# A change to a kernel

A Trainium2 kernel in raw Bass. Each change is traced through the code before it is run; then its result is given, and at the end why.

## The inputs

From the reference program:

~~~python
kernel_name = 'mk_sandwich_d1_jaxref_r8_4e29d8'
~~~

The reference program's inputs, by name, type and shape:

~~~text
L0_attn_x: float32 [16, 512, 128]
L0_attn_ln_w: float32 [4, 128]
L0_attn_ln_b: float32 [4, 128]
L0_attn_log_dt: float32 [4, 128]
L0_attn_A_re_log: float32 [4, 128, 32]
L0_attn_A_im: float32 [4, 128, 32]
L0_attn_C_re: float32 [4, 128, 32]
L0_attn_C_im: float32 [4, 128, 32]
L0_attn_D_skip: float32 [4, 128]
L0_attn_W_out: float32 [4, 256, 128]
L0_attn_b_out: float32 [4, 256]
L0_ffn_w1: float32 [8, 512, 128]
L0_ffn_w2: float32 [8, 128, 256]
L0_ffn_router_w: float32 [8, 128]
~~~

## The kernel

This version passes the check below. Parts that the changes do not touch are left out, as marked.

~~~python
import concourse.bass as bass
from concourse import mybir
from contextlib import ExitStack
P = 128
NL, H, N = 4, 128, 32
B, L = 16, 512
J = L // P
TILES = J * B
CHUNK = 16
CHUNKS = TILES // CHUNK
PART = 8
NORMS = TILES // PART
# ... lines 13 to 18 left out
E, I = 8, 256
# ... lines 20 to 22 left out
MOST_CHOICE = max(n for _, n in CHOICES)
DENSE = (3, 14, 15)
DENSE_CHOICES = [CHOICE_OF[q] for q in DENSE]
SEGMENTS = ((0, 12), (16, 20), (36, 20))
SEGS = len(SEGMENTS)
MOST = max(n for _, n in SEGMENTS)
XP = 2 * P
XTS = [(2 * P * tiles + E * (XP - 1)) // XP for _, tiles in SEGMENTS]
FIRSTS = [sum(XTS[:g]) for g in range(SEGS)]
EXPERT_TILES = sum(XTS)
MOST_X = max(XTS)
UNROLL = 4
RING = 4
DENSE_PAIRS = 2 * len(DENSE)
DENSE_STEPS = E * DENSE_PAIRS
H_AT = {q: q + 4 for q in range(QUADS)}
H_AT[14], H_AT[15] = 17, 18
COPY_LAG = 11
CHOOSE_AT, COUNT_AT, PLACE_AT = (14, 20, 25), (15, 21), (16, 22)
LAST_STEPS = QUADS + COPY_LAG
IN_QUADS = 27
AT_LOGITS = 3
NA, NB = 16, 32
GROUP = 4
GROUPS = H // GROUP
SLOTS = 12
TOEP_SLOTS = SLOTS + 3
WORK_SLOTS = 8
Z2_BY_DVE = 2
GATHERED = [q for q in range(QUADS) if q not in DENSE]
# ... lines 53 to 58 stand in the diff
F32 = mybir.dt.float32
F16 = mybir.dt.float16
BF16 = mybir.dt.bfloat16
I32 = mybir.dt.int32
U32 = mybir.dt.uint32
ALU = mybir.AluOpType
ACT = mybir.ActivationFunctionType
AX = mybir.AxisListType
TWO_PI = 6.283185307179586
TWO_PI_HI = 6.28125
TWO_PI_LO = TWO_PI - TWO_PI_HI
Z_SCALE = 1024.0
K_SCALE = 8192.0
W_SCALE = 256.0
ROUND = 12582912.0
ROOT_SEED = 1597463007.0
PI = 3.1415925
TURN = 6.283185
class Steps:
    def __init__(self, eng, sem, base=0):
        self.eng, self.sem, self.base, self.n = eng, sem, base, 0
    def done(self, ins):
        ins.then_inc(self.sem, 1)
        self.n += 1
    def after(self):
        self.eng.wait_ge(self.sem, self.base + self.n)
EARLY = 4
LATE = 4
BEFORE = 2 * E * len([q for q in DENSE if 4 * q < SEGMENTS[1][0]])
AFTER = BEFORE + EXPERT_TILES
# ... lines 89 to 152 left out
def build(nc, x, a_re_log, a_im, c_re, c_im, log_dt, d_skip, ln_w, ln_b, w_out, b_rows, w1, w2, router, out):
# ... lines 154 to 157 left out
    with ctx:
# ... lines 159 to 166 left out
        toep = sb("toep", [P, SLOTS, GROUP, L])
# ... lines 168 to 170 left out
        y_conv = zbuf[:, :].rearrange("p (q g c t) -> p q g c t", g=GROUPS, c=GROUP, t=4)
# ... lines 172 to 187 left out
        toep_last = sb("toep_last", [P, GROUP, L])
# ... lines 189 to 215 left out
        sm = sb("sm", [P, 16, H])
        d_row = glu_work[:].rearrange("p a b n -> p (a b n)").rearrange("p (h b) -> p h b", h=H)
        d_sel = sb("d_sel", [P, NL, NA])
        iota = sb("iota", [P, NB])
        def big(buf, at, n):
            return buf[:, at:at + H * n].rearrange("p (h n) -> p h n", h=H)
        q_re = big(zbuf, 0, NB)
        q_im = big(zbuf, H * NB, NB)
        ybuf_flat = toep[:, WORK_SLOTS:SLOTS].rearrange("p s g l -> p (s g l)")
        cp_re = big(ybuf_flat, 0, NA)
        cp_im = big(ybuf_flat, H * NA, NA)
        q_ang = big(ybuf_flat, 2 * H * NA, NB)
        q_mag = big(toep_flat, 4 * H * NA, NB)
        p_ang = big(toep_flat, 0, NA)
        p_cnt = big(toep_flat, H * NA, NA)
        p_mag = big(toep_flat, 2 * H * NA, NA)
        p_sin = big(toep_flat, 3 * H * NA, NA)
        cp_blk = toep_flat[:, 6 * H * NA:8 * H * NA].rearrange("p (s k c l a) -> p s k c l a", s=2, k=2, c=16, l=NL)
        k_sb = q_ang[0:NL * NA].bitcast(F16).rearrange("p h (b k) -> p h b k", k=2)
# ... lines 235 to 250 left out
        def part(n, *dims):
# ... lines 252 to 254 left out
        w1_16 = part(E * 2 * I).bitcast(F16).rearrange("p (k e n) -> p k e n", k=2, e=E)
        w2_all = part(E * 2 * H)
        tiles_in_out = part(E // 2 * 2 * I)
# ... lines 258 to 263 left out
        equal, left = (part(MOST_CHOICE * E).rearrange("p (t e) -> p t e", e=E) for _ in range(2))
        found = part(MOST_CHOICE).rearrange("p (t o) -> p t o", o=1)
        logits = part(TILES * E).rearrange("p (t e) -> p t e", e=E)
        top = part(2 * TILES).rearrange("p (k t) -> p k t", k=2)
        total = part(TILES)
        z2T = part(1024).rearrange("p (s n) -> p s n", s=2)
        x_tile = tiles_in_out[:, 0:RING * 2 * H].rearrange("p (s t h) -> p s t h", s=RING, t=2)
        y_tile = tiles_in_out[:, RING * 2 * H:2 * RING * 2 * H].rearrange("p (s n) -> p s n", s=RING)
        xT = part(RING * XP).bitcast(F16).rearrange("p (s n) -> p s n", s=RING)
        tile_work = glu_work[:].rearrange("p a b n -> p (a b n)").rearrange("p (s n) -> p s n", n=I // P * XP)
        gate_act, inner = tile_work[:, 0:2], tile_work[:, 2:6]
        slot = part(2 * TILES).bitcast(U32).rearrange("p (k t) -> p k t", k=2)
        eps_of = part(TILES)
        slot_f = part(2 * MOST).rearrange("p (k t) -> p k t", k=2)
        hot_of = part(2 * MOST_CHOICE * E).rearrange("p (k t e) -> p k t e", k=2, e=E)
        place = part(MOST * E).rearrange("p (t e) -> p t e", e=E)
        n_tiles, ends, base = (part(E) for _ in range(3))
        past = part(MOST_X * E).rearrange("p (i e) -> p i e", e=E)
        owner_f = part(MOST_X)
        at[0] = -(-at[0] // 4) * 4
        owner_of = part(EXPERT_TILES).bitcast(I32)
        mask = part(MOST_CHOICE * E // 2).bitcast(BF16).rearrange("p (t e) -> p t e", e=E)
        below = part(P // 2).bitcast(BF16)
        all_ones = part(P // 2).bitcast(BF16)
        xT_dense = part(DENSE_PAIRS * XP).bitcast(F16).rearrange("p (s n) -> p s n", s=DENSE_PAIRS)
        dense_sum = part(4 * len(DENSE) * H).rearrange("p (t h) -> p t h", h=H)
        dense_lead, dense_gate = (part(4 * len(DENSE) * E).rearrange("p (t e) -> p t e", e=E) for _ in range(2))
        tile_no = part(MOST_X)
        ones8 = part(E)
        rank = part(E)
        assert at[0] <= WORK_SLOTS * GROUP * L, at[0]
# ... lines 295 to 303 left out
        s_x, s_par, s_wts, s_scale = sem("x_loaded"), sem("par_loaded"), sem("weights_loaded"), sem("scale_rows_loaded")
        s_const, s_iota, s_sel = sem("const_ready"), sem("iota_ready"), sem("sel_ready")
        s_dve, s_lay_dve = sem("dve_steps"), sem("layer_dve_steps")
# ... lines 307 to 315 left out
        s_pmag_done, s_qmag_done = sem("p_mag_done"), sem("q_mag_done")
        s_qcyc, s_ptrig, s_qtrig = sem("q_cycles"), sem("p_trig"), sem("q_trig")
        s_cp, s_qready, s_dpad = sem("cp_ready"), sem("q_ready"), sem("dpad_ready")
        s_blk, s_kps, s_ksb = sem("blk_staged"), sem("kernel_psum"), sem("kernel_evacuated")
# ... lines 320 to 326 left out
        s_kd, s_kz = [sem(f"kernels_stored{kg}") for kg in range(H // 16)], sem("pad_stored")
        s_var, s_rstd = sem("ln_var"), sem("ln_rstd")
        s_toep = [sem(f"toep_loaded{s}") for s in range(TOEP_SLOTS)]
# ... lines 330 to 353 left out
        glu16 = glu_work.rearrange("p a b n -> p (a b n)").bitcast(F16).rearrange("p (s g l k) -> p s g l k", s=2, g=GROUP, k=2)
        def toep_slot(g):
            s = g % TOEP_SLOTS
# ... lines 357 to 361 left out
        def _(sp):
# ... lines 363 to 373 left out
            sp.dma_start(hres[:, :, :], x).then_inc(s_x, 16)
            sp.dma_start(lnb[:, :], ln_b).then_inc(s_wts, 16)
            sp.dma_start(w_cur[:, :], bass.AP(ln_w.tensor, 0, [[0, P], [1, H]])).then_inc(s_w_in, 16)
            sp.dma_start(router_sb[:, :], router).then_inc(s_wts, 16)
            sp.wait_ge(s_const, 1)
            sp.dma_start(kd[:, :, 0:KPAD, :].rearrange("l h k i -> h l (k i)"),
                         zeros.bitcast(F16)).then_inc(s_kz, 16)
            for g in range(SEGS):
                sp.dma_start(z_sorted[g][:, :].rearrange("(p n k) h -> p n (k h)", p=P, k=4),
                             ln_tmp[:, 0:4, :].rearrange("p a h -> p (a h)").unsqueeze(1)
                             .to_broadcast([P, (XTS[g] + XTS[g] % 2) * XP // P // 4, 4 * H])).then_inc(s_fill, 16)
            def load_group(layer, g):
                s = g % TOEP_SLOTS
                if g == TOEP_SLOTS:
                    sp.wait_ge(s_z, (layer + 1) * QUADS)
                    sp.dma_start(k_row, bass.AP(kd, layer * (H * KROW * 2) + KPAD * 2, [[KROW * 2, P], [1, 2 * L]])
                                 .bitcast(F32)).then_inc(s_k_row, 16)
                    sp.dma_start(wo, bass.AP(w_out.tensor, layer * (2 * H), [[NL * 2 * H, P], [1, 2 * H]])).then_inc(s_wo_in, 16)
                    sp.dma_start(b_rest[0], bass.AP(b_rows.tensor, layer * (2 * H), [[0, 3], [1, 2 * H]])).then_inc(s_brow, 16)
                last_user = g - TOEP_SLOTS if g >= TOEP_SLOTS else max(range(s, GROUPS, TOEP_SLOTS)) - GROUPS
                if SLOTS <= g < SLOTS + 2 and not (isinstance(layer, int) and layer == 0):
                    sp.wait_ge(s_hadd, layer * QUADS)
                    if g == SLOTS:
                        sp.dma_start(w_cur[:, :], bass.AP(ln_w.tensor, layer * H, [[0, P], [1, H]])).then_inc(s_w_in, 16)
                elif g >= TOEP_SLOTS or not (isinstance(layer, int) and layer == 0):
                    sp.wait_ge(s_conv, layer * GROUPS + (GROUPS + last_user + 1))
                first = KPAD - (P - 1)
                src = bass.AP(kd, layer * (H * KROW * 2) + (g * GROUP * KROW + first) * 2,
                              [[2, P], [KROW * 2, GROUP], [1, 2 * L]])
                sp.dma_start(toep_slot(g).rearrange("p g l k -> p g (l k)"), src).then_inc(s_toep[s], 16)
            def load_kernels(layer, groups=range(GROUPS)):
# ... lines 405 to 411 stand in the diff
                    sp.dma_start(kd[layer, kg * 16:(kg + 1) * 16, KPAD:KROW, :].rearrange("h (a b) k -> a h (b k)", b=NB),
                                 k_sb[layer * NA:(layer + 1) * NA, kg * 16:(kg + 1) * 16].rearrange("p h b k -> p h (b k)")
                                 ).then_inc(s_kd[kg], 16)
                for g in early.get(kg, ()):
                    if g == 0:
# ... lines 417 to 425 stand in the diff
            sp.wait_ge(s_bu, NL)
            sp.wait_ge(s_wo, 2 * NL)
            sp.dma_start(stage[0], w1[:, 0:E // 2, :]).then_inc(s_ew[0], 16)
            last_in_ybuf = max(g for g in range(GROUPS) if WORK_SLOTS <= g % TOEP_SLOTS < SLOTS)
            sp.wait_ge(s_conv, GROUPS + (NL - 1) * GROUPS + last_in_ybuf + 1)
            sp.dma_start(ybuf[:, :, :], x).then_inc(s_x2, 16)
            sp.wait_ge(s_conv, GROUPS + NL * GROUPS)
            sp.dma_start(stage[1], w1[:, E // 2:E, :]).then_inc(s_ew[1], 16)
            sp.dma_start(w2_all, w2.rearrange("p e c n -> p (e c n)")).then_inc(s_ew[2], 16)
            def rows(buf, n):
                return buf[n * XP:(n + 1) * XP, :].rearrange("(p t) h -> p (t h)", t=2)
            def load(n):
                g = [n >= first for first in FIRSTS].count(True) - 1
                if n == FIRSTS[g]:
                    sp.wait_ge(s_scat[g], 16 * 2 * SEGMENTS[g][1])
                if n >= RING:
                    sp.wait_ge(s_xT, n - RING + 1)
                sp.dma_start(x_tile[:, n % RING].rearrange("p t h -> p (t h)"),
                             rows(z_sorted[g], n - FIRSTS[g])).then_inc(s_xt[n % RING], 16)
            def store(n):
                g = [n >= first for first in FIRSTS].count(True) - 1
                sp.wait_ge(s_yout, n // 2 + 1)
                sp.dma_start(rows(y_sorted[g], n - FIRSTS[g]), y_tile[:, n % RING, :]).then_inc(s_yt[n % RING], 16)
            sp.wait_ge(s_wlo, 2)
            LAG = 12
            for n in range(0, EXPERT_TILES + LAG + 1, 2):
                for tile in (n, n + 1):
                    if tile < EXPERT_TILES:
                        load(tile)
# ... lines 455 to 457 left out
            for i, q in enumerate(NORM_ORDER):
                tiles = slice(4 * q, 4 * q + 4)
# ... lines 460 to 463 left out
        def _(pool):
            nc.gpsimd.memset(ln_tmp[:, 0:4, :], 0.0).then_inc(s_const, 1)
            nc.gpsimd.iota(iota[:, 0:NB], pattern=[[1, NB]], base=0, channel_multiplier=0,
# ... lines 467 to 474 left out
            for layer in range(NL):
                rows = slice(layer * N, (layer + 1) * N)
# ... lines 477 to 490 left out
            def moments_of(steps, quads, stats, sums, diff, m2, s_in):
                n = len(quads) * 4
                first = quads[0] % 4 * 4
                at = slice(first, first + n)
                mean_u, rstd_u, shift_u = (tiles_of(buf, quads) for buf in (mean_of, rstd_of, shift_of))
                steps.done(G.tensor_tensor(sums[:, at, :], stats[:, at, 1:3], stats[:, at, 4:6], ALU.add))
                steps.done(G.tensor_tensor(diff[:, at], stats[:, at, 1], stats[:, at, 4], ALU.subtract))
# ... lines 498 to 507 left out
            def weigh(layer):
                pool.wait_ge(s_w_in, (layer + 1) * 16)
                for g in range(GROUPS - 2):
                    pool.wait_ge(s_y, 4 + layer * GROUPS + g + 1)
                    y = y_conv[:, :, g]
                    w = w_cur[:, g * GROUP:(g + 1) * GROUP].unsqueeze(1).unsqueeze(3).to_broadcast([P, QUADS, GROUP, 4])
# ... lines 514 to 522 left out
            pool.wait_ge(s_conv, GROUPS + NL * GROUPS)
# ... lines 524 to 595 left out
        def _(act):
# ... lines 597 to 599 left out
            A(sm[:, 2, :], par[:, 0, :], ACT.Exp).then_inc(s_exp1, 1)
            act.wait_ge(s_small, 1)
            A(sm[:, 3, :], sm[:, 1, :], ACT.Tanh, scale=0.5).then_inc(s_exp1, 1)
            for a in range(NA):
                A(p_mag[:, :, a], sm[:, 1, :], ACT.Exp, scale=float(NB * a)).then_inc(s_pmag_done, 1)
            for b in range(NB):
                A(q_mag[:, :, b], sm[:, 1, :], ACT.Exp, scale=float(b)).then_inc(s_qmag_done, 1)
            act.wait_ge(s_iota, 2)
            act.wait_ge(s_pcyc, 1)
            A(sm[:, 5, :], sm[:, 4, :], ACT.Sin).then_inc(s_e2, 1)
            A(sm[:, 6, :], sm[:, 4, :], ACT.Sin, scale=0.5).then_inc(s_e2, 1)
            A(sm[:, 7, :], sm[:, 4, :], ACT.Abs).then_inc(s_act, 1)
            act.wait_ge(s_pcyc, 2)
            A(p_sin, p_ang, ACT.Sin, scale=-TURN).then_inc(s_ptrig, 1)
            act.wait_ge(s_act, 1)
            A(sm[:, 8, :], sm[:, 7, :], ACT.Sin, bias=half_pi[:, 0:1], scale=-1.0).then_inc(s_e2, 1)
            act.wait_ge(s_ptrig, 1)
            A(p_ang, p_ang, ACT.Abs).then_inc(s_act, 1)
            act.wait_ge(s_act, 2)
            A(p_cnt, p_ang, ACT.Sin, bias=half_pi[:, 0:1], scale=-TURN).then_inc(s_ptrig, 1)
            act.wait_ge(s_qcyc, 1)
            A(q_im, q_ang, ACT.Sin, scale=TURN).then_inc(s_qtrig, 1)
            act.wait_ge(s_qtrig, 1)
            A(q_ang, q_ang, ACT.Abs).then_inc(s_act, 1)
            act.wait_ge(s_act, 3)
            A(q_re, q_ang, ACT.Sin, bias=half_pi[:, 0:1], scale=-TURN).then_inc(s_qtrig, 1)
            def block(g):
                act.wait_ge(s_kps, g + 1)
                for layer in range(NL):
                    rows = slice(layer * N, (layer + 1) * N)
# ... lines 630 to 638 stand in the diff
            act.wait_ge(s_pwT, 1)
            A(unscale[:, :], bank[3][:, 0:P:N], ACT.Copy).then_inc(s_unscale, 1)
            act.wait_ge(s_unscale, 1)
            def normalize(q, base, unit, by_dve):
                act.wait_ge(s_norm_in, unit)
                if q >= len(norm_bufs):
                    act.wait_ge(s_z, base * QUADS + q - len(norm_bufs) + 1)
                rstd_q, shift_q = tiles_of(rstd_of, [q]), tiles_of(shift_of, [q])
                for k in range(4 - by_dve):
                    A(norm_bufs[q % len(norm_bufs)][:, :, k], hres[:, q * 4 + k, :], ACT.Identity,
                      scale=rstd_q[:, k:k + 1], bias=shift_q[:, k:k + 1]).then_inc(s_norm, 1)
            def high_part(q, base, norms, norms_dve, scale=2.0 * Z_SCALE):
                act.wait_ge(s_norm, norms)
                act.wait_ge(s_norm_dve, norms_dve)
                A(z_conv[:, q, :, :, 0], norm_bufs[q % len(norm_bufs)], ACT.Copy, scale=scale).then_inc(s_z1, 1)
            act.wait_ge(s_kz, 16)
            act.wait_ge(s_fill, 16 * SEGS)
            FIRST = 4 - FIRST_DVE_TILES
            for q in range(QUADS + 1):
                if q < QUADS:
                    normalize(q, 0, q // 4 + 1, FIRST_DVE_TILES)
                if q > 0:
                    high_part(q - 1, 0, q * FIRST, q * FIRST_DVE_TILES, 1.0)
            def in_place(quads):
                for q in quads:
                    act.wait_ge(s_h_in, q // 4 + 1)
                    act.wait_ge(s_norm, (q + 1) * FIRST)
                    act.wait_ge(s_norm_dve, (q + 1) * FIRST_DVE_TILES)
                    rstd_q, shift_q = tiles_of(rstd_h, [q]), tiles_of(shift_h, [q])
                    for k in range(4):
                        tile = hres[:, q * 4 + k, :]
                        A(tile, tile, ACT.Identity, scale=rstd_q[:, k:k + 1], bias=shift_q[:, k:k + 1]).then_inc(s_h, 1)
            def in_conv(layer):
# ... lines 672 to 676 left out
                A(y_bias.rearrange("p j h t -> p (j h) t"), bank[4].unsqueeze(2).to_broadcast([P, J * H, 4]), ACT.Copy).then_inc(s_yb, 1)
                act.wait_ge(s_wo_in, (layer + 1) * 16)
                for half, scale in ((0, 0.5), (1, 1.0)):
                    cols = slice(half * H, (half + 1) * H)
# ... lines 681 to 719 left out
            def high_weights(i):
                act.wait_ge(s_ew[i], 16)
                if i == 0:
                    act.wait_ge(s_conv, GROUPS + NL * GROUPS)
# ... lines 724 to 741 left out
            def z2T_copy(q):
                act.wait_ge(s_z2T, q + 1)
                if q in DENSE:
                    pairs = slice(2 * DENSE.index(q), 2 * DENSE.index(q) + 2)
# ... lines 746 to 802 left out
                woven(s)
            def root(i):
                first, n = NORM_GROUPS[i]
                act.wait_ge(s_var, 2 * CHUNKS + i + 1)
                A(all_tiles(rstd_of)[:, first:first + n], y_var[:, first:first + n], ACT.Sqrt).then_inc(s_root, 1)
            def last_normalize(q):
                i = [first <= 4 * q < first + n for first, n in NORM_GROUPS].index(True)
                act.wait_ge(s_last_in, i + 1)
                for t in range(4 * q, 4 * q + 4):
                    y1 = y_of(0, t)[:, 0, :]
                    A(y1, y1, ACT.Identity, scale=all_tiles(rstd_of)[:, t:t + 1],
                      bias=all_tiles(shift_of)[:, t:t + 1]).then_inc(s_last, 1)
            def woven(s):
                if s.at == EXP_AT:
                    exponentials()
                for q in NORM_ORDER:
                    if s.turn is None and NORM_AT[q] == s.at:
                        last_normalize(q)
                for i in range(len(NORM_GROUPS)):
                    if s.turn is None and ROOT_AT[i] == s.at:
                        root(i)
            cycles(act, cycle, TURNS_WOVEN, LAST_CYCLE)
        @block.tensor
        def _(pe):
            MM = nc.tensor.matmul
            pe.wait_ge(s_same, NL)
            pe.wait_ge(s_bound_in, 1)
            MM(bank[2][:, 0:H], same_layer, sm[:, 0, :], start=True, stop=True).then_inc(s_bound, 1)
            pe.wait_ge(s_pw, 1)
            pe.wait_ge(s_sel, 5)
# ... lines 833 to 840 stand in the diff
                    MM(bank[s][0:NL * NA, :], d_sel[:, :, :].rearrange("p l a -> p (l a)"),
                       d_row[:, bass.ds((g2 * 2 + s) * 16, 16), :], start=True, stop=False)
                    for c in range(16):
                        for k, q in ((0, q_re), (1, q_im)):
                            last = MM(bank[s][0:NL * NA, c * NB:(c + 1) * NB],
                                      cp_blk[:, s, k, c, :, :].rearrange("p l a -> p (l a)"),
                                      q[:, bass.ds((g2 * 2 + s) * 16 + c, 1), :].rearrange("p a b -> p (a b)"),
                                      start=False, stop=(c == 15 and k == 1))
                    last.then_inc(s_kps, 1)
            pe.wait_ge(s_ones, 1)
            pe.sem_inc(s_conv, GROUPS)
            pe.wait_ge(s_wts, 16 * 2)
            def convolve(layer):
                pe.wait_ge(s_z, (layer + 1) * QUADS)
                for g in range(GROUPS):
                    users = len(range(g % TOEP_SLOTS, GROUPS, TOEP_SLOTS))
                    pe.wait_ge(s_toep[g % TOEP_SLOTS], (layer * users + g // TOEP_SLOTS + 1) * 16)
                    pe.wait_ge(s_y, layer * GROUPS + g + 1)
                    for c in range(GROUP):
                        dst = bank[g % 4][:, :].rearrange("p (c q n) -> p c q n", c=GROUP, n=8)[:, c]
                        for d in range(J):
                            for k in range(2):
                                last = MM(dst[:, d * (B // 4):, :], toep_slot(g)[:, c, d * P:(d + 1) * P, k],
                                          z_conv[:, 0:QUADS - d * (B // 4), g * GROUP + c].rearrange("p q t k -> p q (t k)"),
                                          start=(d == 0 and k == 0), stop=(d == J - 1 and k == 1))
                    last.then_inc(s_conv, 1)
                    if g == TURN_GROUP:
                        pe.wait_ge(s_k_sum, layer + 1)
                        for j in range(J):
                            last = nc.tensor.transpose(bank[4][:, j * P:(j + 1) * P], k_sum[:, j * P:(j + 1) * P], ident[:, :])
                        last.then_inc(s_yb_ps, 1)
                pe.wait_ge(s_yfull, (layer + 1) * GROUPS)
                pe.wait_ge(s_wo, 2 * (layer + 1))
                pe.wait_ge(s_bu, layer + 1)
            def glu_parts(layer):
# ... lines 876 to 882 left out
                def weights(q):
                    pe.wait_ge(s_glu, layer * QUADS + q + 1)
                    b = bu_cur[:, :].unsqueeze(1).to_broadcast([3, 2, 2 * H])
# ... lines 886 to 922 left out
            def count(c):
# ... lines 924 to 931 left out
                for t in range(n - 1):
                    MM(ranks[:, (t + 1) * E:].rearrange("p (t e) -> p t e", e=E), all_ones,
                       mask[:, skip + t:skip + t + 1, :].to_broadcast([P, n - 1 - t, E]), start=False, stop=(t == n - 2))
# ... lines 935 to 970 left out
            def weights_at(s, at, n):
                e = expert_of(s)
                return slice(e + at, e + at + n) if s.dense else bass.ds(e + at, n)
# ... lines 974 to 1021 left out
        def _(dve):
# ... lines 1023 to 1027 left out
            def turn_off(out, ang, cnt):
                st.done(TS(cnt, ang, 1.0 / TWO_PI, ROUND, ALU.mult, ALU.add))
                st.after()
                st.done(TS(cnt, cnt, ROUND, None, ALU.subtract))
# ... lines 1032 to 1036 left out
            def part_of_turn(ang, cnt, unit, n):
                st.done(TT(ang, over(unit, n), iota[:, 0:n].unsqueeze(1).to_broadcast([P, H, n]), ALU.mult))
# ... lines 1039 to 1041 left out
                return STT(ang, cnt, ROUND, ang, ALU.subtract, ALU.subtract)
            def over(v, n):
                return v.unsqueeze(2).to_broadcast([P, H, n])
            def first_moments(c):
                mean_c, var_c = mean_of[:, c], var[:, :]
                for k in range(CHUNK):
                    st.done(V.bn_stats(stats[:, k, :], hres[:, c * CHUNK + k, :]))
                st.after()
                st.done(TT(mean_c, stats[:, :, 1], stats[:, :, 4], ALU.add))
                st.done(TT(diff[:, :], stats[:, :, 1], stats[:, :, 4], ALU.subtract))
                st.done(TT(m2[:, :], stats[:, :, 2], stats[:, :, 5], ALU.add))
                st.after()
                st.done(TS(mean_c, mean_c, 0.5, None, ALU.mult))
                st.done(STT(diff[:, :], diff[:, :], 0.25, diff[:, :], ALU.mult, ALU.mult))
                st.done(TS(m2[:, :], m2[:, :], 1.0 / H, None, ALU.mult))
                st.after()
                st.done(TT(var_c, m2[:, :], diff[:, :], ALU.add))
                st.after()
                TS(var_z[:, c], var_c, (1.0 + EPS) / Z_SCALE ** 2, EPS ** 2 / Z_SCALE ** 2, ALU.mult, ALU.add).then_inc(s_var, 1)
                TS(var_h[:, c], var_c, EPS, None, ALU.add).then_inc(s_var, 1)
            def first_shifts(c):
                dve.wait_ge(s_rstd, 2 * c + 1)
                STT(shift_of[:, c], mean_of[:, c], -1.0, rstd_of[:, c], ALU.mult, ALU.mult).then_inc(s_norm_in, 1)
                dve.wait_ge(s_rstd, 2 * c + 2)
                STT(shift_h[:, c], mean_of[:, c], -1.0, rstd_h[:, c], ALU.mult, ALU.mult).then_inc(s_h_in, 1)
            st.done(V.memset(d_row, 0.0))
            dve.wait_ge(s_exp1, 2)
            STT(sm[:, 1, :], sm[:, 2, :], -1.0, sm[:, 0, :], ALU.mult, ALU.mult).then_inc(s_small, 1)
            st.done(TT(sm[:, 9, :], par[:, 2, :], sm[:, 0, :], ALU.mult))
            st.after()
            turn_off(sm[:, 11, :], sm[:, 9, :], sm[:, 10, :])
            TS(sm[:, 4, :], sm[:, 11, :], PI, -PI, ALU.min, ALU.max).then_inc(s_pcyc, 1)
            st.done(TS(sm[:, 14, :], sm[:, 11, :], 1.0 / TWO_PI, None, ALU.mult))
            st.done(TS(sm[:, 12, :], sm[:, 11, :], float(NB), None, ALU.mult))
            st.after()
            turn_off(sm[:, 13, :], sm[:, 12, :], sm[:, 10, :])
            st.done(TS(sm[:, 15, :], sm[:, 13, :], 1.0 / TWO_PI, None, ALU.mult))
            st.after()
# ... lines 1080 to 1087 stand in the diff
            dve.wait_ge(s_e2, 3)
            st.done(TS(sm[:, 10, :], t, -1.0, 1.0, ALU.mult, ALU.add))
            st.after()
            st.done(V.reciprocal(sm[:, 10, :], sm[:, 10, :]))
            st.after()
            st.done(STT(sm[:, 11, :], t, 2.0, sm[:, 10, :], ALU.mult, ALU.mult))
            st.done(STT(sm[:, 14, :], sin_h, -2.0, sin_h, ALU.mult, ALU.mult))
            st.after()
            st.done(TT(e_re, sm[:, 11, :], cos_y, ALU.mult))
            st.done(STT(e_im, sm[:, 11, :], 1.0, sin_y, ALU.add, ALU.mult))
            st.after()
            st.done(TT(e_re, e_re, sm[:, 14, :], ALU.add))
            st.after()
            st.done(STT(sm[:, 14, :], e_re, -1.0, sm[:, 2, :], ALU.mult, ALU.mult))
            st.done(TT(sm[:, 15, :], e_im, aim, ALU.mult))
            st.done(STT(sm[:, 10, :], e_im, -1.0, sm[:, 2, :], ALU.mult, ALU.mult))
            st.done(TT(sm[:, 11, :], e_re, aim, ALU.mult))
            st.done(TT(sm[:, 7, :], sm[:, 2, :], sm[:, 2, :], ALU.mult))
            st.done(TT(sm[:, 4, :], aim, aim, ALU.mult))
            st.after()
            st.done(TT(sm[:, 14, :], sm[:, 14, :], sm[:, 15, :], ALU.add))
            st.done(TT(sm[:, 10, :], sm[:, 10, :], sm[:, 11, :], ALU.subtract))
            st.done(TT(sm[:, 7, :], sm[:, 7, :], sm[:, 4, :], ALU.add))
            st.after()
            st.done(V.reciprocal(sm[:, 7, :], sm[:, 7, :]))
            st.after()
            st.done(STT(sm[:, 14, :], sm[:, 14, :], 2.0, sm[:, 7, :], ALU.mult, ALU.mult))
            st.done(STT(sm[:, 10, :], sm[:, 10, :], 2.0, sm[:, 7, :], ALU.mult, ALU.mult))
            st.after()
            st.done(TT(sm[:, 11, :], par[:, 3, :], sm[:, 14, :], ALU.mult))
            st.done(TT(sm[:, 12, :], par[:, 4, :], sm[:, 10, :], ALU.mult))
            st.done(TT(sm[:, 13, :], par[:, 3, :], sm[:, 10, :], ALU.mult))
            st.done(TT(sm[:, 15, :], par[:, 4, :], sm[:, 14, :], ALU.mult))
            st.after()
            st.done(TT(sm[:, 11, :], sm[:, 11, :], sm[:, 12, :], ALU.subtract))
            st.done(TT(sm[:, 13, :], sm[:, 13, :], sm[:, 15, :], ALU.add))
            st.after()
            def magnitude(out, a):
                return TS(out.bitcast(U32), a.bitcast(U32), 0x7FFFFFFF, None, ALU.bitwise_and)
            def power(out, a):
                return TS(out.bitcast(U32), a.bitcast(U32), 0x7F800000, None, ALU.bitwise_and)
            dve.wait_ge(s_scale, 16 * NL)
            st.done(magnitude(sm[:, 14, :], sm[:, 11, :]))
            st.done(magnitude(sm[:, 15, :], sm[:, 13, :]))
            st.done(magnitude(sm[:, 10, :], par[:, 7, :]))
            st.after()
            TT(sm[:, 0, :], sm[:, 14, :], sm[:, 15, :], ALU.add).then_inc(s_bound_in, 1)
            dve.wait_ge(s_bound, 1)
            st.done(TT(sm[:, 10, :], bank[2][:, 0:H], sm[:, 10, :], ALU.add))
            st.after()
            st.done(TS(sm[:, 10, :], sm[:, 10, :], 1e-30, None, ALU.max))
            st.after()
            st.done(power(sm[:, 10, :], sm[:, 10, :]))
            st.after()
            TS(sm[:, 0, :], sm[:, 10, :], 1.0 / (K_SCALE * Z_SCALE), None, ALU.mult).then_inc(s_pw, 1)
            st.done(V.reciprocal(sm[:, 14, :], sm[:, 10, :]))
            st.after()
            st.done(STT(sm[:, 11, :], sm[:, 14, :], K_SCALE, sm[:, 11, :], ALU.mult, ALU.mult))
            st.done(STT(sm[:, 13, :], sm[:, 14, :], K_SCALE, sm[:, 13, :], ALU.mult, ALU.mult))
            STT(d_row[:, :, 0:1], sm[:, 14, :].unsqueeze(2), K_SCALE, par[:, 7, :].unsqueeze(2),
                ALU.mult, ALU.mult).then_inc(s_dpad, 1)
# ... lines 1149 to 1170 stand in the diff
                rstd_q, shift_q = tiles_of(rstd_of, [q]), tiles_of(shift_of, [q])
                for k in range(4 - by_dve, 4):
                    TS(norm_bufs[q % len(norm_bufs)][:, :, k], hres[:, q * 4 + k, :], rstd_q[:, k:k + 1],
                       shift_q[:, k:k + 1], ALU.mult, ALU.add).then_inc(s_norm_dve, 1)
            def low_part(q, i, scale=2.0 * Z_SCALE):
                dve.wait_ge(s_z1, i + 1)
                hi, lo = (z_conv[:, q, :, :, k] for k in range(2))
                STT(lo, norm_bufs[q % len(norm_bufs)], scale, hi, ALU.mult, ALU.subtract).then_inc(s_z, 1)
            def row(buf, t):
                return buf[:, bass.ds(t, 1), :].rearrange("p a h -> p (a h)")
            def evacuate(g):
                dve.wait_ge(s_kps, 2 + g + 1)
                k_ps = bank[g % 2][0:NL * NA, :].rearrange("p (c b) -> p c b", b=NB)
                part = [k_sb[:, g * 16:(g + 1) * 16, :, k] for k in range(2)]
# ... lines 1185 to 1207 stand in the diff
                    low_part(q - 2, q - 2, 1.0)
            LAYER_STEPS = 12
            dve.sem_inc(s_y, 4)
            def in_conv(layer):
                sp = Steps(dve, s_lay_dve, layer * LAYER_STEPS)
                def reduce(g):
                    dve.wait_ge(s_conv, GROUPS + layer * GROUPS + g + 1)
                    V.tensor_reduce(y_conv[:, :, g].rearrange("p q c t -> p c q t"),
                                    bank[g % 4][:, :].rearrange("p (c q t k) -> p c q t k", c=GROUP, t=4, k=2),
                                    AX.X, ALU.add).then_inc(s_y, 1)
                def bias(g):
                    if g >= GROUPS - 2:
                        dve.wait_ge(s_w_in, (layer + 1) * 16)
                        dve.wait_ge(s_y, 4 + layer * GROUPS + g + 1)
                        sp.done(TT(y_conv[:, :, g], y_conv[:, :, g],
                                   w_cur[:, g * GROUP:(g + 1) * GROUP].unsqueeze(1).unsqueeze(3).to_broadcast([P, QUADS, GROUP, 4]),
                                   ALU.mult))
                        sp.after()
                    else:
                        dve.wait_ge(s_yw, layer * (GROUPS - 2) + g + 1)
                    y = y_conv[:, :, g].rearrange("p (j b) c t -> p j b (c t)", j=J)
                    b = (y_bias[:, :, g * GROUP:(g + 1) * GROUP].rearrange("p j c t -> p j (c t)").unsqueeze(2)
                         .to_broadcast([P, J, B // 4, GROUP * 4]))
                    TT(y, y, b, ALU.add).then_inc(s_yfull, 1)
                def kernel_sum():
                    dve.wait_ge(s_k_row, (layer + 1) * 16)
                    sp.done(TT(k_sum, k_pair[:, :, 0], k_pair[:, :, 1], ALU.add))
                    sp.after()
                    sp.done(V.tensor_tensor_scan(k_sum, one[:, :].to_broadcast([P, L]), k_sum, 0.0, ALU.mult, ALU.add))
# ... lines 1237 to 1239 left out
                def bias_rows():
# ... lines 1241 to 1243 left out
                    for k in range(3):
                        sp.done(V.tensor_copy(b_piece[:, k], b_rest[k]))
                        sp.after()
                        if k < 2:
                            sp.done(TT(b_rest[k + 1], b_rest[k], b_piece[:, k], ALU.subtract))
# ... lines 1249 to 1255 left out
                for g in range(GROUPS):
# ... lines 1257 to 1267 left out
                for g in range(biased, GROUPS):
# ... lines 1269 to 1314 left out
            def add_x(q):
                tiles = slice(q * 4, (q + 1) * 4)
# ... lines 1317 to 1325 left out
            def z2_moments(c):
# ... lines 1327 to 1330 left out
                st.done(TT(z2_diff, z2_stats[:, :, 1], z2_stats[:, :, 4], ALU.subtract))
# ... lines 1332 to 1350 left out
            def low_weights(i):
                dve.wait_ge(s_whi, i + 1)
                STT(pair_of[i][:, 1], stage[i], W_SCALE, pair_of[i][:, 0], ALU.mult, ALU.subtract).then_inc(s_wlo, 1)
# ... lines 1354 to 1358 left out
            def best_of(c, k):
                first, n = CHOICES[c]
                tiles = slice(first, first + n)
                def wide(v):
                    return v.to_broadcast([P, n, E])
# ... lines 1364 to 1370 left out
                best, hot = top[:, k, tiles].unsqueeze(2), hot_of[:, k, 0:n]
# ... lines 1372 to 1376 left out
                st.done(TT(equal_c, equal_c, rank.unsqueeze(1).to_broadcast([P, n, E]), ALU.mult))
# ... lines 1378 to 1384 left out
            def mark(c):
                first, n = CHOICES[c]
                TT(mask[:, 0:n], hot_of[:, 0, 0:n], hot_of[:, 1, 0:n], ALU.add).then_inc(s_mask, 1)
                for d, q in enumerate(DENSE):
                    if DENSE_CHOICES[d] == c:
                        quad, quad_d = slice(4 * q, 4 * q + 4), slice(4 * d, 4 * d + 4)
                        TT(dense_lead[:, quad_d], logits[:, quad, :],
                           top[:, 0, quad].unsqueeze(2).to_broadcast([P, 4, E]), ALU.subtract).then_inc(s_dlead, 1)
# ... lines 1393 to 1399 left out
            def dense_low(d):
                dve.wait_ge(s_z2sb, DENSE[d] + 1)
                STT(xT_dense[:, 2 * d:2 * d + 2, XP:2 * XP], z2T[:, DENSE[d] % 2, :].rearrange("p (s n) -> p s n", s=2),
                    2.0 * Z_SCALE, xT_dense[:, 2 * d:2 * d + 2, 0:XP], ALU.mult, ALU.subtract).then_inc(s_dlow, 1)
# ... lines 1404 to 1409 left out
            def leads():
                dve.wait_ge(s_dlead, len(DENSE))
                TT(logits, logits, top[:, 0, :].unsqueeze(2).to_broadcast([P, TILES, E]), ALU.subtract).then_inc(s_lead, 1)
                TT(top[:, 1, :], top[:, 1, :], top[:, 0, :], ALU.subtract).then_inc(s_lead, 1)
            def token_sums():
                dve.wait_ge(s_lexp, 2)
                st.done(V.tensor_reduce(total.unsqueeze(2), logits, AX.X, ALU.add))
                st.after()
                st.done(STT(eps_of, total, EPS, total, ALU.mult, ALU.mult))
            def bases(g):
# ... lines 1420 to 1426 left out
                st.done(TS(n_tiles, n_tiles, ROUND, None, ALU.subtract))
# ... lines 1428 to 1430 left out
                st.done(TT(base, ends, n_tiles, ALU.subtract))
                st.done(TT(past[0:1, 0:xt], tile_no[0:1, 0:xt].unsqueeze(2).to_broadcast([1, xt, E]),
                           ends[0:1].unsqueeze(1).to_broadcast([1, xt, E]), ALU.is_ge))
                st.after()
                st.done(TS(base, base, float(XP), None, ALU.mult))
                st.done(V.tensor_reduce(owner_f[0:1, 0:xt].unsqueeze(2), past[0:1, 0:xt], AX.X, ALU.add))
                st.after()
                st.done(TS(owner_of[0:1, FIRSTS[g]:FIRSTS[g] + xt], owner_f[0:1, 0:xt], E - 1.0, float(WE), ALU.min, ALU.mult))
            def slots(g):
# ... lines 1440 to 1443 left out
                st.done(TT(place[:, 0:tiles], ranks, base.unsqueeze(1).to_broadcast([P, tiles, E]), ALU.add))
# ... lines 1445 to 1448 left out
                for k in range(2):
                    st.done(V.tensor_reduce(slot_f[:, k, 0:tiles].unsqueeze(2), hot_g[:, k], AX.X, ALU.add))
# ... lines 1451 to 1478 left out
            def xT_low(tiles):
# ... lines 1480 to 1482 left out
                STT(xT[:, m:m + n, XP:2 * XP], bank[m // 2].rearrange("p (s n) -> p s n", s=2)[:, 0:n], 2.0 * Z_SCALE,
                    xT[:, m:m + n, 0:XP], ALU.mult, ALU.subtract).then_inc(s_xTsb, 1)
# ... lines 1485 to 1517 left out
            def last_moments(i):
                first, n = NORM_GROUPS[i]
                of = slice(first, first + n)
                mean_i = all_tiles(mean_of)[:, of]
                st.after()
                st.done(TT(mean_i, y_stats[:, of, 1], y_stats[:, of, 4], ALU.add))
                st.done(TT(y_diff[:, of], y_stats[:, of, 1], y_stats[:, of, 4], ALU.subtract))
                st.done(TT(y_m2[:, of], y_stats[:, of, 2], y_stats[:, of, 5], ALU.add))
                st.after()
                st.done(TS(mean_i, mean_i, 0.5, None, ALU.mult))
                st.done(STT(y_diff[:, of], y_diff[:, of], 0.25, y_diff[:, of], ALU.mult, ALU.mult))
                st.done(STT(y_m2[:, of], y_m2[:, of], 1.0 / H, eps_of[:, of], ALU.mult, ALU.add))
                st.after()
                TT(y_var[:, of], y_m2[:, of], y_diff[:, of], ALU.add).then_inc(s_var, 1)
# ... lines 1532 to 1538 left out
            def result(q):
                tiles = slice(4 * q, 4 * q + 4)
                dve.wait_ge(s_last, 4 * (NORM_ORDER.index(q) + 1))
                TT(hres[:, tiles, :], y_of(0, 4 * q, 4), hres[:, tiles, :], ALU.add).then_inc(s_res, 1)
            def woven(s):
# ... lines 1544 to 1547 left out
                if s.at == GATE_AT:
                    gates(slice(0, 4), 1)
# ... lines 1550 to 1556 left out
                if s.at == GATES_AT:
                    gates(slice(4, 4 * len(DENSE)), 2)
# ... lines 1559 to 1597 left out
~~~

## The check

Each version is built for the chip and then run in the instruction-level simulator with its race detector on. The run must end, and the outputs must be finite and agree with the reference within bounds. A version can fail by a data race, a semaphore race, a deadlock, NaN or inf, wrong values, a read of memory that it has not written, or a refusal by the build. The simulator fills memory that was never written with NaN and refuses most reads of bytes that still belong to an earlier tile.

## Change 1, to the kernel above

~~~diff
--- before.py
+++ after.py
@@ -53,6 +53,7 @@
 WEIGHT_STEPS = (19, 20)
 SUM_GROUP, TURN_GROUP, BIAS_LAG = 5, 9, 11
 KPAD = 128
+PARTS_OF_H = 4
 H_AHEAD = 8
 KROW = KPAD + L
 EPS = 1e-5
@@ -405,7 +406,7 @@
                 for g in groups:
                     load_group(layer, g)
             KERNEL_GROUPS = H // 16
-            early = {1: (0, 1), 2: (2, 3), 3: (4,), 4: (5,), 5: (TOEP_SLOTS - 1,)}
+            early = {3: (0, 1, 2), 4: (3, 4), 5: (5, TOEP_SLOTS - 1)}
             for kg in range(KERNEL_GROUPS):
                 sp.wait_ge(s_ksb, 2 + kg + 1)
                 for layer in range(NL):
@@ -417,9 +418,13 @@
                         sp.wait_ge(s_kz, 16)
                     sp.wait_ge(s_kd[g * GROUP // 16], 16 * NL)
                     load_group(0, g)
+            sp.wait_ge(s_kps, 2 + KERNEL_GROUPS)
+            for g in (6, 7, 8, 9, 12, 13):
+                sp.wait_ge(s_kd[g * GROUP // 16], 16 * NL)
+                load_group(0, g)
             for kg in range(2, KERNEL_GROUPS):
                 sp.wait_ge(s_kd[kg], 16 * NL)
-            load_kernels(0, [g for g in range(6, GROUPS) if g != TOEP_SLOTS - 1])
+            load_kernels(0, [10, 11, *range(TOEP_SLOTS, GROUPS)])
             with sp.Fori(1, NL - 1) as layer:
                 load_kernels(layer)
             load_kernels(NL - 1)
@@ -630,9 +635,9 @@
                     for k, src in ((0, cp_re), (1, cp_im)):
                         A(cp_blk[rows, g % 2, k, :, layer, :], src[rows, g * 16:(g + 1) * 16, :],
                           ACT.Copy).then_inc(s_blk, 1)
-            act.wait_ge(s_cp, 1)
             act.wait_ge(s_blk0, 1)
             for g in range(H // 16):
+                act.wait_ge(s_cp, g * PARTS_OF_H * 16 // H + 1)
                 block(g)
             act.wait_ge(s_kps, 2 + H // 16)
             act.wait_ge(s_wts, 16 * 2)
@@ -833,8 +838,8 @@
             nc.tensor.transpose(bank[3][:, 0:P], sm[:, 0, :], ident[:, :]).then_inc(s_pwT, 1)
             pe.sem_inc(s_kps, 2)
             pe.wait_ge(s_dpad, 1)
-            pe.wait_ge(s_qready, 2)
             with pe.Fori(0, 4) as g2:
+                pe.wait_ge(s_qready, g2 * 2 + 2)
                 for s in range(2):
                     pe.wait_ge(s_blk, (g2 * 2 + s + 1) * 2 * NL)
                     pe.wait_ge(s_ksb, g2 * 2 + s + 1)
@@ -1080,8 +1085,6 @@
             dve.wait_ge(s_iota, 2)
             part_of_turn(p_ang, cp_re, sm[:, 15, :], NA).then_inc(s_pcyc, 1)
             part_of_turn(q_ang, q_re, sm[:, 14, :], NB).then_inc(s_qcyc, 1)
-            dve.wait_ge(s_x, 16)
-            first_moments(0)
             t, sin_y, sin_h, cos_y, e_re, e_im = (sm[:, k, :] for k in (3, 5, 6, 8, 12, 13))
             aim = par[:, 2, :]
             dve.wait_ge(s_exp1, 3)
@@ -1149,22 +1152,25 @@
             st.after()
             dve.wait_ge(s_pmag_done, NA)
             dve.wait_ge(s_ptrig, 2)
-            st.done(TT(p_cnt, p_cnt, p_mag, ALU.mult))
-            st.done(TT(p_sin, p_sin, p_mag, ALU.mult))
-            st.after()
-            c_r, c_i = over(sm[:, 11, :], NA), over(sm[:, 13, :], NA)
-            st.done(TT(cp_re, c_r, p_cnt, ALU.mult))
-            st.done(TT(p_ang, c_i, p_sin, ALU.mult))
-            st.done(TT(cp_im, c_r, p_sin, ALU.mult))
-            st.done(TT(p_mag, c_i, p_cnt, ALU.mult))
-            st.after()
-            st.done(TT(cp_re, cp_re, p_ang, ALU.subtract))
-            TT(cp_im, cp_im, p_mag, ALU.add).then_inc(s_cp, 1)
-            st.after()
-            dve.wait_ge(s_qmag_done, NB)
-            dve.wait_ge(s_qtrig, 2)
-            TT(q_re, q_re, q_mag, ALU.mult).then_inc(s_qready, 1)
-            TT(q_im, q_im, q_mag, ALU.mult).then_inc(s_qready, 1)
+            def coefficients(part):
+                n = H // PARTS_OF_H
+                of = slice(part * n, (part + 1) * n)
+                st.done(TT(p_cnt[:, of], p_cnt[:, of], p_mag[:, of], ALU.mult))
+                st.done(TT(p_sin[:, of], p_sin[:, of], p_mag[:, of], ALU.mult))
+                st.after()
+                c_r, c_i = (sm[:, k, of].unsqueeze(2).to_broadcast([P, n, NA]) for k in (11, 13))
+                st.done(TT(cp_re[:, of], c_r, p_cnt[:, of], ALU.mult))
+                st.done(TT(p_ang[:, of], c_i, p_sin[:, of], ALU.mult))
+                st.done(TT(cp_im[:, of], c_r, p_sin[:, of], ALU.mult))
+                st.done(TT(p_mag[:, of], c_i, p_cnt[:, of], ALU.mult))
+                st.after()
+                st.done(TT(cp_re[:, of], cp_re[:, of], p_ang[:, of], ALU.subtract))
+                TT(cp_im[:, of], cp_im[:, of], p_mag[:, of], ALU.add).then_inc(s_cp, 1)
+                if part == 0:
+                    dve.wait_ge(s_qmag_done, NB)
+                    dve.wait_ge(s_qtrig, 2)
+                TT(q_re[:, of], q_re[:, of], q_mag[:, of], ALU.mult).then_inc(s_qready, 1)
+                TT(q_im[:, of], q_im[:, of], q_mag[:, of], ALU.mult).then_inc(s_qready, 1)
             def normalize(q, by_dve, z_done):
                 if z_done is not None:
                     dve.wait_ge(s_z, z_done)
@@ -1185,23 +1191,35 @@
                 V.tensor_copy(part[0], k_ps).then_inc(s_k1, 1)
                 dve.wait_ge(s_k1, g + 1)
                 TT(part[1], k_ps, part[0], ALU.subtract).then_inc(s_ksb, 1)
+            coefficients(0)
+            coefficients(1)
+            evacuate(0)
+            coefficients(2)
+            evacuate(1)
+            evacuate(2)
+            coefficients(3)
+            evacuate(3)
+            evacuate(4)
+            dve.wait_ge(s_x, 16)
+            first_moments(0)
+            evacuate(5)
             first_moments(1)
-            evacuate(0)
             first_shifts(0)
+            evacuate(6)
             first_moments(2)
-            evacuate(1)
             first_shifts(1)
-            first_moments(3)
-            first_shifts(2)
-            for g in range(2, H // 16):
-                evacuate(g)
-            first_shifts(3)
+            evacuate(7)
             V.memset(ones, 1.0).then_inc(s_ones, 1)
             V.memset(one[:, :], 1.0).then_inc(s_ones, 1)
             dve.wait_ge(s_ones, 2)
             dve.wait_ge(s_kz, 16)
             dve.wait_ge(s_fill, 16 * SEGS)
             for q in range(QUADS + 2):
+                if q == 2:
+                    first_moments(3)
+                    first_shifts(2)
+                if q == 8:
+                    first_shifts(3)
                 if q < QUADS:
                     normalize(q, FIRST_DVE_TILES, q - len(norm_bufs) + 1 if q >= len(norm_bufs) else None)
                 if q > 1:
~~~

### Trace

1. The diff, hunk by hunk.
 - `PARTS_OF_H = 4`: a new constant.
 - `early` becomes `{3: (0,1,2), 4: (3,4), 5: (5,14)}`: toep slots 0-5 and 14, `s_toep`, `s_kd`.
 - New SP wait `s_kps >= 10`, then loads of groups 6-9, 12 and 13; the final layer-0 list becomes `[10, 11, *range(15, 32)]`.
 - ACT: the `s_cp` wait moves into the block loop.
 - PE: the `s_qready` wait moves into the Fori.
 - DVE: `first_moments(0)` and its `s_x` wait are removed from the early part.
 - DVE: `coefficients(part)` splits the cp and q products by 32 heads.
 - DVE: a new order of coefficients, evacuations, moments and shifts. Moments 3 and shifts 2 move to q == 2 of the normalize loop, shifts 3 to q == 8.

2. Memory map. A slot is GROUP*L = 2048 floats, and H*NA = 2048. `p_ang` is slot 0, `p_cnt` 1, `p_mag` 2, `p_sin` 3, `q_mag` 4-5 and `cp_blk` 6-7. `ybuf_flat` starts at slot 8, so `cp_re` is 8, `cp_im` 9, and `q_ang`/`k_sb` 10-11. `glu16` holds 2*GROUP*L*2 halves, two slots, which fits slots 12-13, and `d_row` covers that buffer. Slot 14 is `toep_last`. `toep_slot`'s own lines are partly left out.

3. Early loads. At kg = 3 SP has passed `s_ksb >= 6`, so evacuate(3) is done. In DVE order coefficients(3) precedes evacuate(3). Could its last reads of `p_ang` and `p_mag` still be open? `TT(cp_im...)` increments `s_cp`, which SP does not wait for. The Trainium skill's page "TensorE: Matmul & The Clock Gate" calls the VectorE queue strict FIFO. In addition, evacuate(3) holds a wait on `s_k1` for its own copy, and its subtract comes behind that. The reads therefore precede the increment that SP sees. At kg = 4 and 5 slots 3, 4 and 5 are free likewise, as `q_mag` is last read in coefficients(3).

4. Does the DRAM source exist in time? Group g needs kernel group g//4: 0,1,2,3 need 0; 4,5 need 1; 14 needs 3. Each load waits on `s_kd[g * GROUP // 16]` at 16*NL. Group 14 at kg = 5 needs the store of kg = 3, already issued. Groups 6,7 need 1, 8,9 need 2, and 12,13 need 3, all issued by the end of the loop. The `s_kz` wait stays at g == 0, now in kg = 3.

5. Late loads. `cp_blk` (6,7) and `d_row` (12,13) are read by PE until the last group: `s_kps` = 2 + 8 = 10. Slots 8,9 are read by ACT's blocks. PE passed `s_blk >= 64` before its last group, so `s_kps >= 10` covers those too. Slots 10,11 hold `k_sb`, which the stores read; kd 0 and 1 were waited by earlier loads and 2-7 by the loop before `load_kernels`. Coverage: 0-5, 14, 6-9, 12, 13, 10, 11, 15-31 makes 32 groups, each once. Slot reuse at g >= 15 keeps its `s_conv` wait.

6. Wait values on ACT. `g * PARTS_OF_H * 16 // H + 1` is g*64//128+1: 1,1,2,2,3,3,4,4. Block g reads heads 16g to 16g+15, part g//2. At g = 7 heads 112-127 are in part 3, `s_cp` = 4. `cp_re` is counted on `s_dve` but stands before the `cp_im` that raises `s_cp` in the same FIFO, so it has finished first.

7. Wait values on PE. `g2 * 2 + 2` is 2,4,6,8; each part raises `s_qready` twice, q_re then q_im, on one engine. Trip g2 reads heads 32*g2 to 32*g2+31, exactly part g2. DVE's in-place product on part g2+1 meanwhile touches other bytes. Only DVE increments here in the printed code, so no other increment meets the wait.

8. Inside `coefficients`. `p_cnt` and `p_sin` are written, then `st.after()`; four products, then `st.after()`; then the two sums. The q products need `s_qmag_done` 32 and `s_qtrig` 2, waited in part 0 and standing for later parts. `sm[:, k, of].unsqueeze(2).to_broadcast([P, n, NA])` is [128, 32, 16], matching `p_cnt[:, of]`. `sm` 11 and 13 were scaled before the `st.after()` above. The dropped `st.after()` before the q products guarded no shared bytes.

9. Evacuate over `q_ang`. evacuate(0) writes `k_sb` after coefficients(0) waited `s_qtrig >= 2`, so ACT's last read of `q_ang` has ended. Later coefficients do not touch `q_ang`.

10. Cycle hunt. evacuate(0) needs PE group 0: `s_cp` 1, `s_qready` 2. evacuate(2) needs group 2: `s_cp` 2, `s_qready` 4, `s_ksb` 3 from evacuate(0); all precede it. evacuate(4) needs part 2, evacuate(6) part 3, both earlier. Group g reuses its bank after `s_ksb` g+1, that is evacuate(g-2). No cycle among the printed waits. Could Pool do a root for chunk 0 before it supplies `s_sel` or `s_blk0`? Those Pool lines are left out; nothing printed shows it.

11. Removed early moments. Did their `st.after()` cover anything? Before them `sm[:, 15]` is closed by its own `st.after()`; after them come waits on `s_exp1` and `s_e2`, then `sm[:, 10]`, whose old value was closed already. The `s_x` wait now stands before the first DVE read of `hres`; ACT reads `hres` behind `s_norm_in`.

12. Moved shifts, read by DVE as pointer scalars without a direct wait in `normalize`. The VectorE page warns that such a read can be stale. Chunks 0 and 1 are followed by `dve.wait_ge(s_ones, 2)` on later memsets. Chunk 2, written at q = 2, is read at q = 8. Chunk 3, written at q = 8, is read at q = 12. At q = 11 `low_part(9)` waits `s_z1 >= 10`; ACT raised that only after `s_norm_dve` reached ten quads, which includes DVE's normalize(9), issued after shifts 3. The same chain at q = 7 (`low_part(5)`) closes chunk 2.

13. ACT's side: normalize(8) waits `s_norm_in` 3, raised at DVE's q = 2; normalize(12) waits 4, raised at q = 8. In this loop DVE reaches q = 8 needing from ACT only `s_z1` up to 6, so neither blocks the other. `in_place` of chunk 3 waits `s_h_in` 4, after moments 3 read `hres`.

14. Moments 2 and 3 may now run while ACT fills `norm_bufs` and `z_conv`. If `stats`, `diff`, `m2` or `var` shared those bytes, that would race. Their allocations are left out; no printed line shows an alias.

15. Weighing. No fault follows from the printed lines. The riskiest new access is DMA into slots 0-2 at kg = 3, closed by `sp.wait_ge(s_ksb, 2 + kg + 1)` with evacuate(3) behind coefficients(3). What remains is hidden aliasing of the moment scratch and Pool's order. The forecast is a pass.

Verdict before the run: it passes the check (chance of passing: 83 in 100).

### Result

The version passed the check. It also gave the right result on a Trainium2 chip.

## Why change 1 passed

A near version failed with a data race:

~~~text
RaceCondition: Single-core race (core 0)
WRITE(toep) without proper synchronization with prior op WRITE(toep) which is DVE instruction #98, but this WRITE is only synchronized with DVE instructions through #94. The current op is SDMA packets on HWDGE queue of SP (qSPDynamicHW) engines 0,1,2,3,4,5,6,7,8,9,10,11,12,13,14,15 (#32 on engine 0).
Prior Instruction I-9932 : DVE TensorTensor out=[dt.float32@toep_set+1536:[[24576, 128], [1, 512]]] in=[dt.float32@sm_set+1760:[[2048, 128], [1, 32], [0, 16]], dt.float32@toep_set+7680:[[24576, 128], [1, 512]]] op=AluOpType.mult  update:S[dve_steps]++1
[cut]
~~~

From that version to this one:

~~~diff
--- before.py
+++ after.py
@@ -407,5 +407,5 @@
                     load_group(layer, g)
             KERNEL_GROUPS = H // 16
-            early = {2: (0, 1), 3: (2, 3), 4: (4, 5), 5: (TOEP_SLOTS - 1,)}
+            early = {3: (0, 1, 2), 4: (3, 4), 5: (5, TOEP_SLOTS - 1)}
             for kg in range(KERNEL_GROUPS):
                 sp.wait_ge(s_ksb, 2 + kg + 1)
~~~

The passing version could most easily have broken where SP loads early Toeplitz slots over scratch that DVE still uses. `p_ang` is slot 0 of `toep`, and `coefficients(3)` works on heads 96 to 127, so its `p_ang` product starts at 96*16 = 1536. That is the message's `toep_set+1536` with 512 elements, and the `sm` operand has the matching [32, 16] shape.

In the near version `early` began `2: (0, 1)`. At kg = 2 SP has waited only for `s_ksb` 5, raised by `evacuate(2)`, and the DVE order is `evacuate(2)`, `coefficients(3)`, `evacuate(3)`. The load of group 0 could therefore overwrite part 3. The message shows this: the write is synchronized through DVE #94, while the product is #98.

With `3: (0, 1, 2)` SP waits for `s_ksb` 6 from `evacuate(3)`, which follows all of part 3. The `p_ang` and `p_mag` writes are also closed by `st.after()`, and the last readers stand earlier in VectorE's strict FIFO. Slots 3, 4 and 5 load later still. The deciding rule comes from the code and the message: the awaited increment must follow the last user of the slot.

The trace in hindsight. The forecast was right. Step 3 decided it: `s_ksb >= 6` puts every early load behind `coefficients(3)`, the order the near version lacked. It speaks only of last reads, while the message names a write; step 8's `st.after()` after the four products covers that write. Recounted: the slot map, groups to kernel groups, `s_blk` 64, `s_cp` 1 to 4, `s_qready` 2 to 8, and the `s_z1` chains at q = 7 and 11. Steps 10 and 14 left Pool's order and the moment scratch open, since their lines are left out; the pass shows no deadlock and no race reported there.

To carry over. When scratch work is split into parts interleaved with the steps whose semaphore frees it, check that the awaited step follows the last part in the engine's order, for each buffer a DMA then overwrites.
